# A change to a kernel

A Trainium2 kernel in raw Bass. Each change is traced through the code before it is run; then its result is given, and at the end why.

## The inputs

The reference program's inputs, by name, type and shape:

~~~text
x: float32 [4, 512, 128]
ctx_1024: float32 [4, 77, 128]
mask_BxS2_bf0: bool [4, 77]
L0_attn_Wq: float32 [128, 128]
L0_attn_bq: float32 [128]
L0_attn_Wk: float32 [128, 128]
L0_attn_bk: float32 [128]
L0_attn_Wv: float32 [128, 128]
L0_attn_bv: float32 [128]
L0_attn_Wo: float32 [128, 128]
L0_attn_bo: float32 [128]
L0_xattn_Q_W: float32 [128, 128]
L0_xattn_K_W: float32 [128, 128]
L0_xattn_V_W: float32 [128, 128]
L0_ffn_wqkv: float32 [2, 128, 1536]
L0_ffn_q_scale: float32 [2, 64]
L0_ffn_k_scale: float32 [2, 64]
L0_ffn_wo: float32 [2, 512, 128]
L0_ffn_ln_g: float32 [2, 128]
L0_ffn_ln_b: float32 [2, 128]
L0_ffn_w1: float32 [2, 128, 682]
L0_ffn_b1: float32 [2, 682]
L0_ffn_w2: float32 [2, 341, 128]
L0_ffn_b2: float32 [2, 128]
L1_attn_Wq: float32 [16, 8, 8]
L1_attn_Wk: float32 [16, 8, 8]
L1_attn_Wv: float32 [16, 8, 8]
L1_attn_W_O: float32 [128, 128]
L1_xattn_Wk: float32 [128, 128]
L1_xattn_Wv: float32 [128, 128]
L1_xattn_bv: float32 [128]
L1_xattn_Wq: float32 [128, 128]
L1_xattn_bq: float32 [128]
L1_xattn_Wo: float32 [128, 128]
L1_xattn_bo: float32 [128]
L1_ffn_gate_W: float32 [128, 8]
L1_ffn_gate_b: float32 [8]
L1_ffn_W1: float32 [8, 128, 256]
L1_ffn_b1: float32 [8, 256]
L1_ffn_W2: float32 [8, 256, 128]
L1_ffn_b2: float32 [8, 128]
L1_ffn_ln_gamma: float32 [128]
L1_ffn_ln_beta: float32 [128]
L2_attn_Wq: float32 [128, 128]
L2_attn_Wk: float32 [128, 128]
L2_attn_Wv: float32 [128, 128]
L2_attn_Wo: float32 [128, 128]
L2_attn_bo: float32 [128]
L2_attn_wk_comp: float32 [16]
L2_attn_wv_comp: float32 [16]
L2_attn_pe: float32 [16, 128]
L2_attn_Wg: float32 [128, 3]
L2_attn_bg: float32 [3]
L2_xattn_W: float32 [128, 128]
L2_xattn_b: float32 [128]
L2_xattn_D: float32 [1, 128]
L2_ffn_w_gate: float32 [128, 8]
L2_ffn_w_noise: float32 [128, 8]
L2_ffn_Wd: float32 [8, 128, 64]
L2_ffn_bd: float32 [8, 64]
L2_ffn_Wu: float32 [8, 64, 128]
L2_ffn_bu: float32 [8, 128]
L3_attn_ln_w: float32 [128]
L3_attn_ln_b: float32 [128]
L3_attn_in_proj_w: float32 [128, 512]
L3_attn_in_proj_b: float32 [512]
L3_attn_conv_w: float32 [256, 4]
L3_attn_conv_b: float32 [256]
L3_attn_x_proj_w: float32 [256, 96]
L3_attn_dt_proj_w: float32 [64, 256]
L3_attn_dt_proj_b: float32 [256]
L3_attn_A_log: float32 [256, 16]
L3_attn_D: float32 [256]
L3_attn_out_proj_w: float32 [256, 128]
L3_attn_out_proj_b: float32 [128]
L3_xattn_in_proj_weight: float32 [384, 128]
L3_xattn_in_proj_bias: float32 [384]
L3_xattn_out_proj_weight: float32 [128, 128]
L3_xattn_out_proj_bias: float32 [128]
L3_xattn_lambda_q1: float32 [4]
L3_xattn_lambda_k1: float32 [4]
L3_xattn_lambda_q2: float32 [4]
L3_xattn_lambda_k2: float32 [4]
L3_ffn_w_gate: float32 [512, 128]
L3_ffn_w_up: float32 [512, 128]
L3_ffn_w_down: float32 [128, 512]
~~~

## The kernel

This version passes the check below. Parts that the changes do not touch are left out, as marked.

~~~python
from collections import Counter
import numpy as np
import concourse.bass as bass
from concourse import mybir
F32 = mybir.dt.float32
BF16 = mybir.dt.bfloat16
U32 = mybir.dt.uint32
U8 = mybir.dt.uint8
ALU = mybir.AluOpType
ACT = mybir.ActivationFunctionType
AX = mybir.AxisListType
P = 128
B = 4
T = 512
# ... lines 15 to 104 left out
    own, before = j <= q, j >= q
# ... lines 106 to 221 left out
    where, pieces, parts, at = {}, {}, [], 0
# ... lines 223 to 247 left out
class Lane:
    def __init__(self, net, index):
# ... lines 250 to 261 left out
        self.normed = [nc.alloc_semaphore(f"lane{index}_{k}") for k in ("statistics", "variance", "deviation", "normed", "turned", "features")]
# ... lines 263 to 277 left out
class Signals:
# ... lines 279 to 284 left out
    def up(self, name):
        i = self.index(name)
        self.lane.count[i] += 1
        return self.lane.pool[i], 1
    def at(self, name, n):
        i = self.index(name)
        return self.lane.pool[i], self.start[i] + n
    def lands(self, name):
        i = self.index(name)
        self.lane.count[i] += 16
        return self.lane.pool[i], 16
    def landed(self, name, n):
        return self.at(name, 16 * n)
class Scratch:
    def __init__(self, lane, stage):
        self.lane, self.stage, self.at = lane, stage, 0
# ... lines 301 to 324 left out
        self.spot, at = {}, 0
# ... lines 326 to 334 left out
        self.met = set()
    def take(self, size):
        at, self.next = self.next, self.next + -(-size // 32) * 32
# ... lines 338 to 340 left out
        at = self.take(int(np.prod(shape[1:])) * {F32: 4, BF16: 2, U8: 1}[dt])
        return self.nc.alloc_sbuf_tensor_at(name, shape, dt, offset=at)
    def w(self, key, lo=0, hi=None):
        seg, at, n, r = self.where[key]
# ... lines 345 to 410 left out
class Norm:
    def __init__(self, net, ln, k, j, row):
        self.ln, self.k, self.j, self.x, self.xn = ln, k, j, net.x[:, row, :, :], ln.rows[k % 2]
        self.now, self.to_come = [], []
        self.statistics, self.variance, self.deviation, self.normed, self.turned, self.features = ln.normed
    def wait(self, eng, n=NT):
# ... lines 417 to 423 left out
    def tensor(self, pe, bank, norms):
        for m in norms:
            if m.j is not None:
# ... lines 427 to 430 left out
                last.then_inc(m.turned, 1)
    def scalar(self, act, bank, norms):
        for m in norms:
            if m.j is not None:
                yield
                act.wait_ge(m.turned, m.j + 1)
                act.activation(m.ln.xnT[:, :], bank, ACT.Copy).then_inc(m.features, 1)
    def means(self, v, norms):
        for m in norms:
# ... lines 440 to 447 left out
    def apply(self, v, norms):
        for m in norms:
# ... lines 450 to 456 left out
    def vector(self, v):
        for norms in (self.now, self.to_come):
            yield from self.means(v, norms)
            yield from self.apply(v, norms)
# ... lines 461 to 631 left out
        v_.scalar_tensor_tensor(out=qsel[:, :], in0=ps(0), scalar=w("a0_bq"), in1=w("headmask"),
                                op0=ALU.add, op1=ALU.mult).then_inc(*s.up("qsel_ready"))
# ... lines 634 to 712 left out
        last.then_inc(*s.up("y_in_psum"))
    def scalar(act):
        enter(act)
        yield
        act.wait_ge(*s.at("k_in_psum", 1))
        if relu:
            ln.act_steps.link(act.activation(kT[:, :], ps(1, 0, S2), ACT.Relu, bias=w(bq)))
            act.activation(kT[:, :], kT[:, :], ACT.Copy, scale=w(kd)).then_inc(*s.up("k_ready"))
        else:
            act.activation(kT[:, :], ps(1, 0, S2), ACT.Copy).then_inc(*s.up("k_ready"))
        yield
        act.wait_ge(*s.at("q_in_psum", 1))
        act.activation(qT[:, :], ps(3), ACT.Relu if relu else ACT.Identity, bias=w(bq) if bq else 0.0)\
           .then_inc(*s.up("q_ready"))
        yield
        act.wait_ge(*s.at("max_ready", 1))
        for t in range(NT):
            act.activation(a[:, t, :], sc[:, t, :] if masked else scores[:, t, :], ACT.Exp, bias=nmx[:, t:t + 1], scale=scale,
                           accum_out=den[:, t:t + 1]).then_inc(*s.up("probs_ready"))
        yield
        act.wait_ge(*s.at("aT_in_psum", 1))
        act.activation(aT[:, :], ps(2)[0:S2, :], ACT.Copy).then_inc(*s.up("aT_ready"))
        yield from norm.scalar(act, ps(turn_bank), norm.to_come)
        yield
        if wo:
            act.wait_ge(*s.at("o_in_psum", 1))
            act.activation(oT[:, :], ps(3), ACT.Copy).then_inc(*s.up("oT_ready"))
    def gpsimd(g):
        enter(g)
        yield from norm.gpsimd(g)
    def vector(v):
        enter(v)
        st = ln.vec_steps
        yield from norm.means(v, norm.to_come)
        yield
        if wv:
            v.wait_ge(*s.at("v_in_psum", 1))
            if bv:
                v.tensor_tensor(vt[:, :], ps(2)[0:S2, 0:D], w(bv)[0:S2, :], ALU.add).then_inc(*s.up("v_ready"))
            else:
                v.tensor_copy(vt[:, :], ps(2)[0:S2, 0:D]).then_inc(*s.up("v_ready"))
        if masked:
            st.step(v.tensor_scalar(keep[:, :], net.m8[:, row, :], -1.0, 1.0, ALU.mult, ALU.add))
            st.step(v.tensor_scalar(drop[:, :], net.m8[:, row, :], NEG, None, ALU.mult))
            st.wait()
        yield from norm.apply(v, norm.to_come)
        yield
        if masked:
            v.wait_ge(*s.at("scores_in_psum", 1))
            st.link(v.tensor_tensor(sc[:, :, :], scores, bc(keep[:, :], NT), ALU.mult))
            st.link(v.tensor_tensor(sc[:, :, :], sc[:, :, :], bc(drop[:, :], NT), ALU.add))
            st.link(v.tensor_reduce(mx[:, :], sc[:, :, :], AX.X, ALU.max))
        else:
            v.wait_ge(*s.at("scores_in_psum", 1))
            st.link(v.tensor_reduce(mx[:, :], scores, AX.X, ALU.max))
        v.tensor_scalar(nmx[:, :], mx[:, :], -scale, None, ALU.mult).then_inc(*s.up("max_ready"))
        yield
        v.wait_ge(*s.at("probs_ready", NT))
        st.step(v.reciprocal(rden[:, :], den[:, :]))
        if bo:
            st.step(v.tensor_tensor(x, x, bc(w(bo), NT), ALU.add))
        st.wait()
        yield
        v.wait_ge(*s.at("y_in_psum", 1))
        for t in range(NT):
            last = v.scalar_tensor_tensor(out=x[:, t, :], in0=ps(0)[:, tile(t)], scalar=rden[:, t:t + 1], in1=x[:, t, :],
                                          op0=ALU.mult, op1=ALU.add)
        ln.finish(last)
    return tensor, scalar, gpsimd, vector
def f0_attn(net, ln, row, s, sb, enter, l):
    w, ps, x = net.w, ln.bank, net.x[:, row, :, :]
    norm = ln.norm
    y = norm.xn
    HB, W = F0_HB, T // F0_WIN
    hT = sb("hT", [D, T])
    qT = sb("qT", [P, HB, T])
    kT = sb("kT", [P, HB * T + 3 * F0_WIN])
    va = sb("va", [P, NT, F0_IN])
    vb = sb("vb", [P, NT, F0_IN])
    mx = sb("mx", [P, W, HB])
# ... lines 793 to 799 stand in the diff
    aT = work[:, 3 * T:5 * T].rearrange("p (i b k) -> p i b k", i=2, b=HB)
    oT = work[:, 5 * T:9 * T].rearrange("p (b t) -> p b t", b=HB)
    half = (slice(0, 64), slice(64, P))
    chunk = [(k, hb) for k in "kq" for hb in range(HB)]
    C = len(chunk)
    def projected(n):
        k, hb = chunk[n]
        return kT[:, hb * T:(hb + 1) * T] if k == "k" else qT[:, hb, :]
    def block(n):
        return slice(F0_WIN * n, F0_WIN * (n + 1))
    def tensor(pe):
        enter(pe)
        yield
        if l > 0:
            for t in range(NT):
                last = pe.transpose(ps(0)[:, tile(t)], y[:, t, :], w("ident"))
            last.then_inc(*s.up("yT_in_psum"))
        def norms(n):
            yield
            pe.wait_ge(*s.at("squares_ready", n + 1))
            if n >= 2:
                pe.wait_ge(*s.at("log_ready", n - 1))
            pe.matmul(ps(2 + n % 2), w("pairones"), sq, start=True, stop=True).then_inc(*s.up("norms_in_psum"))
        def values(t):
            yield
            pe.wait_ge(*(s.at("projection_read", 2 * (C - 1 + t)) if t < 2 else s.at("va_ready", t - 1)))
            pe.matmul(ps(t % 2), hT[:, tile(t)], w(f"f0_wv{l}"), start=True, stop=True).then_inc(*s.up("va_in_psum"))
        yield
# ... lines 828 to 840 stand in the diff
        yield
        pe.wait_ge(*s.at("scaled", C))
        band = net.w16("band16").rearrange("p (i k) -> p i k", i=3)
        def scores(c):
            t = c // 2
            yield
            if c >= 2:
                pe.wait_ge(*s.at("shifted", c - 1))
            else:
                pe.wait_ge(*s.at("va_ready", NT - 1 + c))
            bank = ps(c % 2).rearrange("p (b k) -> p b k", b=HB)
            pe.matmul(bank, net.w16("ident16"), bc(band[:, 1 + c % 2 if c else 0, :], HB), start=True, stop=False)
            for hb in range(HB):
                for e in range(2):
                    apart = T // 2 if c % 2 else T // 2 - F0_WIN
                    first = hb * T + F0_WIN * t
                    if c:
                        keys = kT[half[e], first:first + 2 * apart].rearrange("p (h k) -> p h k", h=2)[:, :, 0:F0_WIN]
                        to = bank[half[e], hb, :].rearrange("p (h k) -> p h k", h=2)
                    else:
                        keys, to = kT[half[e], first:first + F0_WIN], bank[half[e], hb, 0:F0_WIN]
                    last = pe.matmul(to, qT[half[e], hb, block(c)], keys, start=False, stop=(hb == HB - 1))
            last.then_inc(*s.up("scores_in_psum"))
        def turn(c):
            yield
            pe.wait_ge(*s.at("probs_ready", c + 1))
            if c >= 1:
                pe.wait_ge(*s.at("aT_ready", c))
            for hb in range(HB):
                last = pe.transpose(ps(2)[:, tile(hb)], a[:, c % 3, hb, :], w("ident"))
            last.then_inc(*s.up("aT_in_psum"))
        def apply(c):
            t = c // 2
            yield
            pe.wait_ge(*s.at("aT_ready", c + 1))
            if c == 0:
                pe.wait_ge(*s.landed("vb_ready", 2))
            if c % 2 == 0 and t >= 1:
                pe.wait_ge(*s.at("oT_ready", t))
            for hb in range(HB):
                for e in range(2):
                    f = slice((2 * hb + e) * F0_HD, (2 * hb + e + 1) * F0_HD)
                    last = pe.matmul(ps(3)[half[e], P * hb + 64 * (c % 2):P * hb + 64 * (c % 2) + 64], (va if c % 2 else vb)[:, t, f],
                                     aT[:, c % 2, hb, half[e]], start=True, stop=True)
            last.then_inc(*s.up("blocks_done"))
        for i in range(W + 3):
            if i >= 3:
                yield from apply(i - 3)
            if 2 <= i < W + 2:
                yield from turn(i - 2)
            if i < W:
                yield from scores(i)
        yield
        pe.wait_ge(*s.at("oT_ready", NT))
        for t in range(NT):
            for hb in range(HB):
                last = pe.matmul(ps(0)[:, tile(t)], oT[:, hb, tile(t)], w(f"f0_wo{l}", hb * D, (hb + 1) * D),
                                 start=(hb == 0), stop=(hb == HB - 1))
        last.then_inc(*s.up("y_in_psum"))
    def scalar(act):
        enter(act)
        yield
        if l > 0:
            act.wait_ge(*s.at("yT_in_psum", 1))
            yT = ps(0)
        else:
            norm.wait_features(act)
            yT = ln.xnT
        act.activation(hT[0:64, :], yT[0:64, :], ACT.Copy).then_inc(*s.up("hT_ready"))
        yield
        act.wait_ge(*s.at("first_shifted", 1))
        act.activation(hT[64:P, 1:T], yT[64:P, 0:T - 1], ACT.Copy).then_inc(*s.up("hT_ready"))
        def log(n):
            yield
            act.wait_ge(*s.at("norms_in_psum", n + 1))
            act.activation(rn[:, n, :], ps(2 + n % 2), ACT.Ln, bias=w("tiny")).then_inc(*s.up("log_ready"))
        def inverse(k):
            yield
            act.wait_ge(*s.at("log_ready", HB * (k + 1)))
            act.activation(rn[:, HB * k:HB * (k + 1), :], rn[:, HB * k:HB * (k + 1), :], ACT.Exp, scale=-0.5).then_inc(*s.up("rn_ready"))
        for n in range(C):
            if n >= 1:
                yield from log(n - 1)
            if n == HB + 1:
                yield from inverse(0)
            yield
            act.wait_ge(*s.at("projected", n + 1))
            if n >= 1:
                act.wait_ge(*s.at("norms_in_psum", n))
            act.activation(sq, ps(n % 2), ACT.Square).then_inc(*s.up("squares_ready"))
        yield from log(C - 1)
        yield from inverse(1)
        for t in range(NT):
            yield
            act.wait_ge(*s.at("va_in_psum", t + 1))
            act.activation(va[:, t, :], ps(t % 2), ACT.Copy).then_inc(*s.up("va_ready"))
        for i in range(W + 3):
            if i >= 4 and i % 2 == 0:
                t = (i - 4) // 2
                yield
                act.wait_ge(*s.at("blocks_done", 2 * (t + 1)))
                act.activation(oT[:, :, tile(t)], ps(3).rearrange("p (b t) -> p b t", b=HB), ACT.Copy).then_inc(*s.up("oT_ready"))
            if 2 <= i < W + 2:
                j = i - 2
                yield
                act.wait_ge(*s.at("aT_in_psum", j + 1))
                if j >= 2:
                    act.wait_ge(*s.at("blocks_done", j - 1))
                act.activation(aT[:, j % 2, :, :], ps(2).rearrange("p (b k) -> p b k", b=HB), ACT.Copy).then_inc(*s.up("aT_ready"))
            yield
            if i < W:
                act.wait_ge(*s.at("shifted", i + 1))
                act.activation(a[:, i % 3, :, :], a[:, i % 3, :, :], ACT.Exp, scale=8.0).then_inc(*s.up("exp_ready"))
    def gpsimd(g):
        enter(g)
        yield from norm.gpsimd(g)
        for n in range(C):
# ... lines 958 to 964 stand in the diff
                yield
                g.wait_ge(*s.at("rden_ready", j + 1))
                g.tensor_tensor(a[:, j % 3, :, :], a[:, j % 3, :, :], bci(rden[:, j, :], P), ALU.mult).then_inc(*s.up("probs_ready"))
    def vector(v_):
        enter(v_)
        st = ln.vec_steps
        yield from norm.vector(v_)
        v_.memset(hT[64:P, 0:1], 0.0).then_inc(*s.up("first_shifted"))
        v_.memset(vb[64:P, 0, :], 0.0).then_inc(*s.up("vb_cleared"))
        def scale(n):
            yield
            v_.wait_ge(*s.at("rn_ready", n // HB + 1))
            v_.wait_ge(*s.at("rotated", n + 1))
            v_.scalar_tensor_tensor(out=projected(n), in0=rn[:, n, :], scalar=1e12, in1=projected(n),
                                    op0=ALU.min, op1=ALU.mult).then_inc(*s.up("scaled"))
        for n, (k, hb) in enumerate(chunk):
            yield
            v_.wait_ge(*s.at("squares_ready", n + 1))
            v_.scalar_tensor_tensor(out=projected(n), in0=ps(n % 2), scalar=w(f"f0_{k}g{l}"), in1=w(f"rot_{k}c"),
                                    op0=ALU.mult, op1=ALU.mult).then_inc(*s.up("projection_read"))
            yield
            if n >= 2:
                v_.wait_ge(*s.landed("turned", 4 * (n - 1)))
            v_.scalar_tensor_tensor(out=t2[:, n % 2, :], in0=ps(n % 2), scalar=w(f"f0_{k}g{l}"), in1=w(f"rot_{k}s"),
                                    op0=ALU.mult, op1=ALU.mult).then_inc(*s.up("projection_read"))
            if n >= HB + 2:
                yield from scale(n - HB - 2)
        yield from scale(HB - 2)
        yield from scale(HB - 1)
        yield from scale(HB)
        yield from scale(HB + 1)
        yield from scale(HB + 2)
        yield from scale(HB + 3)
        for i in range(W + 1):
            if i >= 1:
                j = i - 1
                yield
                v_.wait_ge(*s.at("exp_ready", j + 1))
                st.link(v_.tensor_reduce(den[:, j, :], a[:, j % 3, :, :], AX.X, ALU.add))
                v_.reciprocal(rden[:, j, :], den[:, j, :]).then_inc(*s.up("rden_ready"))
            if i < W:
                bank = ps(i % 2).rearrange("p (b k) -> p b k", b=HB)
                yield
                v_.wait_ge(*s.at("scores_in_psum", i + 1))
                st.link(v_.tensor_reduce(mx[:, i, :], bank, AX.X, ALU.max))
                yield
                if i >= 3:
                    v_.wait_ge(*s.at("aT_in_psum", i - 2))
                v_.tensor_tensor(a[:, i % 3, :, :], bank, bci(mx[:, i, :], P), ALU.subtract).then_inc(*s.up("shifted"))
        yield
        v_.wait_ge(*s.at("y_in_psum", 1))
        ln.finish(v_.tensor_tensor(y[:, :, :], y[:, :, :], by_tile(ps(0)), ALU.add))
    def sync(sp):
# ... lines 1018 to 1030 stand in the diff
def f0_mlp(net, ln, row, s, sb, enter, l):
    w, ps, x = net.w, ln.bank, net.x[:, row, :, :]
    norm = ln.norm
    y = norm.xn
    C = len(F0_CH)
    h = sb("h", [P, NT, D])
    hn = sb("hn", [P, NT, D])
    hT = sb("hT", [D, T])
    gate = sb("gate", [P, C, T])
    u = sb("u", [P, C, T])
    gate_bank, up_bank = (2, 0, 2), (3, 1, 3)
    def tensor(pe):
        enter(pe)
        halves = ps(0, 0, NT * 64).rearrange("p (t d) -> p t d", t=NT)
        pe.matmul(halves, w("shift"), y[:, :, 64:D], start=True, stop=False)
        pe.matmul(halves[:, 1:NT, :], w("carry"), y[:, 0:NT - 1, 64:D], start=False, stop=True).then_inc(*s.up("shift_in_psum"))
        yield from norm_tensor(ln, s, pe, ps(1), src=hn)
        yield
        pe.wait_ge(*s.at("hT_ready", 1))
        for c, (lo, n) in enumerate(F0_CH):
            yield
            if c == 2:
                pe.wait_ge(*s.at("gate_ready", 1))
            pe.matmul(ps(gate_bank[c])[0:n, :], w(f"f0_w1{l}", F0_HID + lo, F0_HID + lo + n), hT[:, :], start=True, stop=True)\
              .then_inc(*s.up("gate_in_psum"))
            yield
            if c == 2:
                pe.wait_ge(*s.at("u_ready", 1))
            pe.matmul(ps(up_bank[c])[0:n, :], w(f"f0_w1{l}", lo, lo + n), hT[:, :], start=True, stop=True)\
              .then_inc(*s.up("up_in_psum"))
        yield
        pe.wait_ge(*s.at("u_ready", C - 1))
        yield from norm.tensor(pe, ps(1), norm.to_come)
        yield
        pe.wait_ge(*s.at("u_ready", C))
        for t in range(NT):
            for c, (_, n) in enumerate(F0_CH):
                last = pe.matmul(ps(0)[:, tile(t)], u[0:n, c, tile(t)], w(f"f0_w2{l}", c * D, (c + 1) * D)[0:n, :],
                                 start=(c == 0), stop=(c == C - 1))
        last.then_inc(*s.up("y_in_psum"))
    def scalar(act):
        enter(act)
        act.activation(h[:, :, 0:64], y[:, :, 0:64], ACT.Copy).then_inc(*s.up("shifted_ready"))
        yield
        act.wait_ge(*s.at("shift_in_psum", 1))
        act.activation(h[:, :, 64:D], ps(0, 0, NT * 64).rearrange("p (t d) -> p t d", t=NT), ACT.Copy)\
           .then_inc(*s.up("shifted_ready"))
        yield
        act.wait_ge(*s.at("normT_in_psum", 1))
        act.activation(hT[:, :], ps(1), ACT.Identity, bias=w(f"f0_b{l}"), scale=w(f"f0_g{l}")).then_inc(*s.up("hT_ready"))
        for c, (_, n) in enumerate(F0_CH):
            yield
            act.wait_ge(*s.at("gate_in_psum", c + 1))
            act.activation(gate[0:n, c, :], ps(gate_bank[c])[0:n, :], ACT.Gelu, bias=w(f"f0_b1g{l}", c, c + 1)[0:n, :])\
               .then_inc(*s.up("gate_ready"))
        yield from norm.scalar(act, ps(1), norm.to_come)
    def gpsimd(g):
        enter(g)
        yield from norm_pool(ln, s, g)
        yield from norm.gpsimd(g)
    def vector(v):
        enter(v)
        st = ln.vec_steps
        yield
        v.wait_ge(*s.at("shifted_ready", 2))
        yield from norm_stats(ln, s, v, h)
        yield from norm_apply(ln, s, v, h, hn)
        st.step(v.tensor_tensor(y[:, :, :], y[:, :, :], bc(w(f"f0_b2{l}"), NT), ALU.add))
        yield from norm.vector(v)
        for c, (_, n) in enumerate(F0_CH):
            yield
            v.wait_ge(*s.at("up_in_psum", c + 1))
            v.wait_ge(*s.at("gate_ready", c + 1))
            v.scalar_tensor_tensor(out=u[0:n, c, :], in0=ps(up_bank[c])[0:n, :], scalar=w(f"f0_b1a{l}", c, c + 1)[0:n, :],
                                   in1=gate[0:n, c, :], op0=ALU.add, op1=ALU.mult).then_inc(*s.up("u_ready"))
        st.wait()
        yield
        v.wait_ge(*s.at("y_in_psum", 1))
        if l < F0_L - 1:
            ln.finish(v.tensor_tensor(y[:, :, :], y[:, :, :], by_tile(ps(0)), ALU.add))
# ... lines 1111 to 1443 left out
        yield from norm_pool(ln, s, g, tag="out_")
# ... lines 1445 to 1501 left out
        yield from norm_stats(ln, s, v, res, tag="out_")
        yield from norm_apply(ln, s, v, res, boost, tag="out_")
# ... lines 1504 to 1513 left out
    J, C, GR = A2_J, A2_C, 4
# ... lines 1515 to 1854 left out
    C = E * M2_H // P
# ... lines 1856 to 1951 left out
    C, NS, R = A3_C, A3_N, A3_R
# ... lines 1953 to 1978 left out
        yield from norm_tensor(ln, s, pe, ps(0), src=hn, tag="inner_")
# ... lines 1980 to 2073 left out
        yield from norm_pool(ln, s, g, tag="inner_")
# ... lines 2075 to 2090 left out
        yield from norm_stats(ln, s, v, norm.xn, tag="inner_")
        yield from norm_apply(ln, s, v, norm.xn, hn, tag="inner_")
# ... lines 2093 to 2354 left out
def l3_ffn(net, ln, row, s, sb, enter):
    w, ps, x = net.w, ln.bank, net.x[:, row, :, :]
    norm = ln.norm
    C = F3_IN // P
# ... lines 2359 to 2372 left out
    work = sb("work", [P, F3_IN])
# ... lines 2374 to 2430 left out
    def vector(v):
# ... lines 2432 to 2450 left out
        for t in range(NT):
# ... lines 2452 to 2469 left out
            st.link(v.tensor_scalar(work[:, :], p[:, b, :], inv2[:, one], ROUND, ALU.mult, ALU.add))
            st.link(v.tensor_scalar(work[:, :], work[:, :], -ROUND, 127.0, ALU.add, ALU.min))
# ... lines 2472 to 2474 left out
            v.tensor_scalar(pq[:, b, :], work[:, :], -128.0, None, ALU.max).then_inc(*s.up("p_quantised"))
# ... lines 2476 to 2483 left out
def prepare(net, ln, row, s, sb, enter):
# ... lines 2485 to 2492 left out
    work = sb("work", [P, 3, F3_IN])
# ... lines 2494 to 2513 left out
    def vector(v):
# ... lines 2515 to 2530 left out
        for i, k in enumerate(F3):
            st.step(v.tensor_scalar(work[:, i, :], w(k), inv[:, i:i + 1], ROUND, ALU.mult, ALU.add))
        st.wait()
        st.link(v.tensor_scalar(work[:, :, :], work[:, :, :], -ROUND, 1.0, ALU.add, ALU.min))
        yield
        v.wait_ge(*s.at("a3_ready", 1))
        ln.finish(v.tensor_scalar(net.q3[:, :, :], work[:, :, :], -1.0, None, ALU.max))
# ... lines 2538 to 2562 left out
def load_tensors(net, sp, inputs, packed, pieces):
    x_in, ctx_in, ctxT_in, mask_in = inputs
    def weights(k, to):
        lo, hi = pieces[k]
        sp.dma_start(to, packed[:, lo:hi]).then_inc(net.loaded[k], 16)
    sp.dma_start(net.x[:, :, :, :], x_in.rearrange("b (t p) d -> p b t d", p=P)).then_inc(net.loaded["rows"], 16)
    weights("base", net.base[:, :])
    sp.dma_start(net.ctxT[:, :, :], ctxT_in.rearrange("b d k -> d b k")).then_inc(net.loaded["rows"], 16)
    sp.dma_start(net.ctxtok[:, :, :], ctx_in.rearrange("b k d -> k b d")).then_inc(net.loaded["rows"], 16)
    sp.dma_start(net.m8[:, :, :], mask_in.unsqueeze(0).to_broadcast([P, B, S2])).then_inc(net.loaded["rows"], 16)
    weights("prepare", net.early[:, :])
def load_weights(net, sp, packed, pieces, plans):
    names = list(net.spot)
    for i, k in enumerate(names):
        lo, hi = net.spot[k]
        earlier = [j for j in names[:i] if net.spot[j][0] < hi and lo < net.spot[j][1]]
        for ln, units in zip(net.lanes, plans):
            over = max([n + 1 for n, u in enumerate(units) if u[0] in earlier], default=0)
            if over:
                sp.wait_ge(ln.done, over)
        sp.dma_start(net.ring[:, lo:hi], packed[:, pieces[k][0]:pieces[k][1]]).then_inc(net.loaded[k], 16)
        yield
def store_rows(net, sp, out, plans, stored):
    last = sorted((max(n for n, u in enumerate(units) if u[3] == row), i, row)
                  for i, units in enumerate(plans) for row in range(i, B, 2))
    for n, i, row in last:
        sp.wait_ge(net.lanes[i].done, n + 1)
        sp.dma_start(out[row].rearrange("(t p) d -> p t d", p=P), net.x[:, row, :, :]).then_inc(stored, 16)
    sp.wait_ge(stored, 16 * B)
ENGINES = ("tensor", "scalar", "gpsimd", "vector", "sync")
HOP = 0.15
# ... lines 2594 to 2598 left out
    def then_inc(self, sem, n):
        self.log.append(("signal", sem, n, self.delay))
class Meter:
    def __init__(self):
        self.log, self.pieces = [], []
    def work(self, us, delay=HOP):
        self.log.append(("work", us))
        return Mark(self.log, delay)
    def wait_ge(self, sem, n):
        self.log.append(("wait", sem, n))
    def sem_inc(self, sem, n):
        self.work(0.05).then_inc(sem, n)
    def matmul(self, out, lhsT, rhs, start, stop):
        rows = lhsT.shape[0]
        share = 0.3 if rows <= 32 else 0.6 if rows <= 64 else 1.0
        return self.work(0.05 + share * width(out) * (0.0006 if rhs.dtype == BF16 else 0.0018))
    def transpose(self, out, in_, identity):
        return self.work(0.06 + 0.0009 * width(out))
    def activation(self, out, in_, func, bias=0.0, scale=1.0, accum_out=None):
        return self.work(0.18 + 0.00084 * width(out) + (0.2 if accum_out is not None else 0.0))
    def tensor_tensor(self, out, in0, in1, op):
        return self.work(0.16 + 0.00104 * width(out))
    def tensor_scalar(self, out, in0, scalar1, scalar2, op0, op1=None):
        return self.work(0.18 + 0.00104 * width(out))
    def scalar_tensor_tensor(self, out, in0, scalar, in1, op0, op1):
        return self.work(0.2 + 0.0011 * width(out))
    def tensor_tensor_reduce(self, out, in0, in1, scale, scalar, op0, op1, accum_out):
        return self.work(0.2 + 0.0011 * width(out))
    def tensor_tensor_scan(self, out, in0, in1, initial, op0, op1):
        return self.work(0.2 + 0.0025 * width(out))
    def tensor_reduce(self, out, in_, axis, op, apply_absolute_value=False):
        return self.work(0.16 + 0.00104 * width(in_))
    def tensor_copy(self, out, in_):
        return self.work(0.16 + 0.00104 * width(out))
    def reciprocal(self, out, in_):
        return self.work(0.16 + 0.00104 * width(out))
    def memset(self, out, value):
        return self.work(0.16 + 0.0006 * width(out))
    def max(self, out, in_):
        return self.work(0.16 + 0.00104 * width(in_))
    def max_index(self, out, in_max, in_values):
        return self.work(0.16 + 0.00104 * width(in_values))
    def match_replace(self, out, in_to_replace, in_values, imm_value):
        return self.work(0.16 + 0.00104 * width(in_values))
    def bn_stats(self, out, in_):
        return self.work(0.16 + 0.00104 * width(in_))
    def bn_aggr(self, out, in_):
        return self.work(0.16)
    def dma_start(self, out, in_):
        return self.work(0.06, 2.2 + 0.002 * width(out))
class Pool(Meter):
    def tensor_tensor(self, out, in0, in1, op):
        return self.work(0.25 + 0.002 * width(out))
    def tensor_scalar(self, out, in0, scalar1, scalar2, op0, op1=None):
        return self.work(0.25 + 0.002 * width(out))
def start_units(net, plans, engines, meters):
    lanes = []
    for ln, units in zip(net.lanes, plans):
        lanes.append([])
        ln.take_steps(meters[ln.index])
        norms = norms_of(net, ln, units)
        for (seg, make, args, row), ln.norm in zip(units, norms):
# ... lines 2661 to 2667 left out
def norms_of(net, ln, units):
    own = [make is not prepare and make is not f0_mlp and args.get("l", 0) == 0 for _, make, args, _ in units]
    turned = [o and u[1] is not l3_attn and u[1] is not l3_ffn for o, u in zip(own, units)]
    norms = [Norm(net, ln, max(sum(own[:n + 1]) - 1, 0), sum(turned[:n]) if turned[n] else None, u[3]) for n, u in enumerate(units)]
    norms[0].now = [norms[0]] if own[0] else []
    for n, m in enumerate(norms):
        m.to_come = [norms[i] for i in (n + 1,) if i < len(norms) and own[i]]
    return norms
# ... lines 2676 to 2683 left out
def plan(streams):
    at = {k: [0, 0] for k in streams}
# ... lines 2686 to 2690 left out
    def part(k):
# ... lines 2692 to 2694 left out
        while j < len(events) and not (events[j][0] == "wait" and (took or signals)):
# ... lines 2696 to 2701 left out
            elif kind == "work":
# ... lines 2703 to 2716 left out
        begin, _, k, (_, took, signals, to) = min(found, key=lambda c: c[:2])
        if at[k][1] == 0:
            order.append(k)
        for sem, n, after in signals:
# ... lines 2721 to 2725 left out
        at[k] = to
    return order
def run_lanes(net, plans, packed, pieces):
# ... lines 2729 to 2736 left out
    for k, n in [("rows", 64), ("base", 16), ("prepare", 16)]:
        first.work(1.0, 5.0).then_inc(net.loaded[k], n)
# ... lines 2739 to 2783 left out
~~~

## The check

Each version is built for the chip and then run in the instruction-level simulator with its race detector on. The run must end, and the outputs must be finite and agree with the reference within bounds. A version can fail by a data race, a semaphore race, a deadlock, NaN or inf, wrong values, a read of memory that it has not written, or a refusal by the build. The simulator fills memory that was never written with NaN and refuses most reads of bytes that still belong to an earlier tile.

## Change 1, to the kernel above

~~~diff
--- before.py
+++ after.py
@@ -793,7 +793,9 @@
     den = sb("den", [P, W, HB])
     rden = sb("rden", [P, W, HB])
     work = sb("work", [P, 12 * T])
-    sq, turned = work[:, 0:T], work[:, T:2 * T]
+    sq = work[:, 0:T]
+    turned = [work[:, T:2 * T], vb[:, 1, :], vb[:, 2, :], vb[:, 3, :]]
+    TURNS = len(turned)
     t2 = work[:, 2 * T:4 * T].rearrange("p (i t) -> p i t", i=2)
     rn = work[:, 4 * T:12 * T].rearrange("p (n t) -> p n t", n=2 * HB)
     a = work[:, 0:3 * T].rearrange("p (i b k) -> p i b k", i=3, b=HB)
@@ -828,13 +830,14 @@
         pe.wait_ge(*s.at("hT_ready", 2))
         tokens = {"k": hT[:, :].rearrange("p (t h k) -> p h t k", t=NT, h=2), "q": hT[:, :]}
         for n, (k, hb) in enumerate(chunk):
-            if n >= 1:
-                yield from norms(n - 1)
+            if n >= 2:
+                yield from norms(n - 2)
             yield
             if n >= 2:
                 pe.wait_ge(*s.at("projection_read", 2 * (n - 1)))
             pe.matmul(ps(n % 2), w(f"f0_w{k}{l}", tile(hb).start, tile(hb).stop), tokens[k], start=True, stop=True)\
               .then_inc(*s.up("projected"))
+        yield from norms(C - 2)
         yield from norms(C - 1)
         for t in range(NT):
             yield from values(t)
@@ -958,7 +961,7 @@
             yield
             g.wait_ge(*s.at("projection_read", 2 * n + 1))
             g.wait_ge(*s.landed("turned", 4 * (n + 1)))
-            g.tensor_tensor(projected(n), projected(n), turned, ALU.add).then_inc(*s.up("rotated"))
+            g.tensor_tensor(projected(n), projected(n), turned[n % TURNS], ALU.add).then_inc(*s.up("rotated"))
         for i in range(W + 1):
             if i >= 1:
                 j = i - 1
@@ -1018,13 +1021,14 @@
         for n in range(C):
             yield
             sp.wait_ge(*s.at("projection_read", 2 * n + 2))
-            if n >= 1:
-                sp.wait_ge(*s.at("rotated", n))
+            if n >= TURNS:
+                sp.wait_ge(*s.at("rotated", n - TURNS + 1))
             for i in range(4):
-                sp.dma_start(turned[32 * (i ^ 1):32 * (i ^ 1) + 32, :], t2[32 * i:32 * i + 32, n % 2, :]).then_inc(*s.lands("turned"))
+                sp.dma_start(turned[n % TURNS][32 * (i ^ 1):32 * (i ^ 1) + 32, :], t2[32 * i:32 * i + 32, n % 2, :]).then_inc(*s.lands("turned"))
         yield
         sp.wait_ge(*s.at("va_ready", NT))
         sp.wait_ge(*s.at("vb_cleared", 1))
+        sp.wait_ge(*s.at("rotated", C))
         sp.dma_start(vb[0:64, :, :], va[0:64, :, :]).then_inc(*s.lands("vb_ready"))
         sp.dma_start(vb[64:P, 1:NT, :], va[64:P, 0:NT - 1, :]).then_inc(*s.lands("vb_ready"))
     return tensor, scalar, gpsimd, vector, sync
~~~

### Trace

1. The hunks, in order.
 - Names: `sq` keeps `work[:, 0:T]`. `turned` becomes four tiles: `work[:, T:2*T]` and `vb[:, 1..3, :]`; `TURNS` is 4.
 - `tensor`: `norms(n - 2)` replaces `norms(n - 1)` in the loop, with `norms(C - 2)` added after it. Touches banks 2 and 3, `squares_ready`, `log_ready`, `norms_in_psum`.
 - `gpsimd`: the add reads `turned[n % TURNS]`.
 - `sync`: the wait on `rotated` moves from n to n - 3 and starts at n = 4. The four DMAs write `turned[n % TURNS]` and still increment the one `turned` semaphore. A wait `rotated` ≥ C is added before the `vb` DMAs.

2. Shapes. `a` splits 3T columns as `i=3, b=HB` and is transposed in blocks of 128, so HB = 4 and C = 8. `va[:, t, :]` takes a copy of a whole bank, 512 columns, so F0_IN = 512 = T, and `vb[:, 1, :]` is 128 × 512 like `work[:, T:2*T]`. Both come from `sb` with no dtype given, so the DMAs do not cast, and the Pool add reads SBUF only. No space is added.

3. Does the PE reorder deadlock? The PE order is now proj 0, proj 1, norms 0, proj 2, norms 1, proj 3, up to norms 5, proj 7, norms 6, norms 7.
 First trip: ScalarE squares chunk 0 after `projected` 1; norms 0 needs `squares_ready` 1. ScalarE then runs log(0), and square 1 needs `projected` 2, already issued.
 Middle: norms 2, before proj 4, needs `squares_ready` 3 and `log_ready` 1. Square 2 follows log(1), which needs norms 1, issued before proj 3. Proj 4 needs `projection_read` 6, which is VectorE chunk 2 after square 2.
 Last: log(6) needs norms 6, which now follows proj 7 and needs square 6. Square 7 then releases norms 7. No cycle here.

4. Are the banks and `sq` still guarded? Proj n reuses bank n % 2 after `projection_read` 2(n - 1), meaning both VectorE reads of chunk n - 2, and those follow the ScalarE square through `squares_ready`. Norms n reuses bank 2 + n % 2 after `log_ready` n - 1, which is log(n - 2). Square n overwrites `sq` after `norms_in_psum` n. All three hold without the old order.

5. VectorE `scale(0)` at n = 6 waits `rn_ready` 1 and `rotated` 1. `inverse(0)` runs on ScalarE before square 5 and needs only logs 0 to 3. Chunk 7 on VectorE follows. That also runs through.

6. Is slot reuse in `turned` closed? Chunk 4 writes slot 0 after `rotated` ≥ 1, so the add of chunk 0 has read it. Chunk 7 writes slot 3 after `rotated` ≥ 4. The count n - TURNS + 1 is exact.

7. Does `vb` collide with its other users? The memset touches `vb[64:P, 0, :]`, block 0, and the slots are blocks 1 to 3. The final DMAs overwrite blocks 1 to 3 after `sp.wait_ge(*s.at("rotated", C))`, by which time all eight adds have read. Entry into the scratch bytes: the first DMA waits `projection_read` 2, which VectorE raises after `enter(v_)`. `a` over `work` is written after scores, which need `scaled` 8 and so `rotated` 8. Closed.

8. How many groups of DMAs now share the `turned` semaphore in flight? Each chunk adds 4 × 16 = 64. The Pool wait for chunk n is `s.landed("turned", 4 * (n + 1))`, that is start + 64(n + 1).
 Previously chunk 1 was issued after `rotated` 1, and the add raising it had waited for all 64 of chunk 0. Only one group was ever pending, so 64 could come from chunk 0 alone.

9. Now n = 0: sync waits `projection_read` 2 and issues four DMAs. n = 1: `if n >= TURNS` is false, so sync waits only `projection_read` 4. VectorE raises 3 and 4 after `squares_ready` 2; its write of `t2[:, 1, :]` has no landing wait since `if n >= 2` is false. `squares_ready` 2 depends on norms 0 and proj 1, not on any DMA. So chunk 1's four DMAs are issued with nothing showing that chunk 0's four landed.
 Pool's first wait is start + 64. The reachable increments total 128: three DMAs of chunk 0 plus one of chunk 1 give 64 as well.

10. Does queue order on the SP engine close this? The Trainium skill's page on DMA bandwidth and descriptors states that completion is not FIFO per issuing engine, and that with two DMAs in flight on one semaphore a wait can pass before the earlier one has landed. Partition slices of 32 rows also spray over several engines. Issue order does not close it.

11. Does a later wait limit the damage? VectorE at n = 2 waits `landed("turned", 4)`, also start + 64, with the same mixture of eight DMAs able to meet it. It then overwrites `t2[:, 0, :]` that chunk 0's DMAs may still be reading. Chunk 2 is issued after that, so the overlap persists: the wait for 128 can be met while chunk 2's increments also arrive. Both consequences (Pool reading `turned[0]` early, VectorE overwriting `t2`) come from the ambiguous wait.

12. Weighing. The PE order, slots, `vb` and space are sound. The fault is that four slots share one counted semaphore: chunks 0 and 1 are both pending when Pool waits for 64. In program terms nothing orders chunk 1's increments after that wait, on any schedule. Data races on `turned[0]` and `t2` follow from it, but the wait itself is met first, so a semaphore race on `turned` is the expected first failure.

Verdict before the run: it fails with a semaphore race (chance of passing: 8 in 100).

### Result

The version failed with a semaphore race.

~~~text
SemaphoreRace: SP (I-1838) increments semaphore 127:lane0_signal21 from 72 to 88 and is not ordered after Pool (I-1848)'s wait for it >= 72, which can be met by SP (I-1820) (incremented it to 24), SP (I-1821) (incremented it to 40), SP (I-1822) (incremented it to 56), SP (I-1823) (incremented it to 72) and also by SP (I-1821) (incremented it to 40), SP (I-1822) (incremented it to 56), SP (I-1823) (incremented it to 72) and this update: on hardware the wait may pass after either.
~~~

## Trying a fix

Steps 8 and 9 found it. From 8, chunk 0's SP I-1820 to I-1823 reach 72, which Pool I-1848 awaits; I-1838, chunk 1's first, can replace I-1820. Alternate chunks need separate counts; `vb_ready` is idle until `rotated` C, so it can serve odd chunks.

~~~diff
--- before.py
+++ after.py
@@ -797,4 +797,5 @@
     turned = [work[:, T:2 * T], vb[:, 1, :], vb[:, 2, :], vb[:, 3, :]]
     TURNS = len(turned)
+    landing = ("turned", "vb_ready")
     t2 = work[:, 2 * T:4 * T].rearrange("p (i t) -> p i t", i=2)
     rn = work[:, 4 * T:12 * T].rearrange("p (n t) -> p n t", n=2 * HB)
@@ -878,5 +879,5 @@
             pe.wait_ge(*s.at("aT_ready", c + 1))
             if c == 0:
-                pe.wait_ge(*s.landed("vb_ready", 2))
+                pe.wait_ge(*s.landed("vb_ready", 4 * (C // 2) + 2))
             if c % 2 == 0 and t >= 1:
                 pe.wait_ge(*s.at("oT_ready", t))
@@ -961,5 +962,5 @@
             yield
             g.wait_ge(*s.at("projection_read", 2 * n + 1))
-            g.wait_ge(*s.landed("turned", 4 * (n + 1)))
+            g.wait_ge(*s.landed(landing[n % 2], 4 * (n // 2 + 1)))
             g.tensor_tensor(projected(n), projected(n), turned[n % TURNS], ALU.add).then_inc(*s.up("rotated"))
         for i in range(W + 1):
@@ -988,5 +989,5 @@
             yield
             if n >= 2:
-                v_.wait_ge(*s.landed("turned", 4 * (n - 1)))
+                v_.wait_ge(*s.landed(landing[n % 2], 4 * (n // 2)))
             v_.scalar_tensor_tensor(out=t2[:, n % 2, :], in0=ps(n % 2), scalar=w(f"f0_{k}g{l}"), in1=w(f"rot_{k}s"),
                                     op0=ALU.mult, op1=ALU.mult).then_inc(*s.up("projection_read"))
@@ -1025,5 +1026,5 @@
                 sp.wait_ge(*s.at("rotated", n - TURNS + 1))
             for i in range(4):
-                sp.dma_start(turned[n % TURNS][32 * (i ^ 1):32 * (i ^ 1) + 32, :], t2[32 * i:32 * i + 32, n % 2, :]).then_inc(*s.lands("turned"))
+                sp.dma_start(turned[n % TURNS][32 * (i ^ 1):32 * (i ^ 1) + 32, :], t2[32 * i:32 * i + 32, n % 2, :]).then_inc(*s.lands(landing[n % 2]))
         yield
         sp.wait_ge(*s.at("va_ready", NT))
~~~

VectorE waits for chunk n - 2 on the same semaphore before writing `t2` for chunk n, and SP waits for that write. Each group's increments therefore follow those counted for the previous group. The final two `vb` DMAs follow `rotated` C, and TensorE counts 16 + 2 landings. No semaphore name or space is added. The main risk is a left-out rule about signal totals, or a hidden second race; both seem unlikely. Chance of passing: 88 in 100.

The patched version passed the check.

The pass confirms that splitting alternate chunks between `turned` and `vb_ready` removes the race; the patched version was not run on a chip. It cures the fault: each group follows the landing of the previous group on its semaphore. No overlap is given up, since the two `t2` halves already limited the groups in flight to two. No run tested the PE reorder alone, so the pass does not isolate it.

## Why change 1 failed

The rule comes from how a wait for a count works: an increment that the wait did not count is safe if it is ordered after the wait, or after the increments that were counted.

In change 1, I-1838 is ordered after neither. In the passing kernel, sync's `rotated` ≥ n kept both orders for Pool's wait, and the second one for VectorE's wait. All four DMAs of a chunk had landed and been read before the next group was issued.

The fault can matter on a chip: the Trainium skill's page on DMA bandwidth and descriptors reports stale data where two DMAs in flight shared a semaphore. Pool could read stale `turned[0]`; this was not run.

The trace in hindsight. Steps 8 to 10 decided it, and they hold. The result settles which fault the checker meets first. The possible early overwrite of `t2[:, 0, :]` in step 11 follows from the code by the same argument, but the message does not name it. The patched version closes it, because VectorE's wait for chunk n - 2 counts only chunks of that parity, and the next such group is issued after that wait. The PE order, slot reuse and `vb` sharing of steps 3 to 7 stand unchanged in the patched version, whose pass agrees with them. Step 2 infers F0_IN = 512 from a bank copy, the constant being unprinted, and step 7 leans on `enter`, whose body is left out.

To carry over. When a change adds buffer slots or loosens a wait so that more DMA groups may be in flight, check each wait on a semaphore that they share: the increments of a later group must be ordered after that wait, or after the increments that it counts.
